# Two-layer compressed interaction network with an MLP head over gathered embeddings

A Trainium2 kernel in raw Bass, and a series of changes to it. Each change is traced through the code, then its result is given.

For each of 16 tiles of 128 samples, GpSimd gathers 39 embedding rows per sample into `emb`, TensorE transposes them into `ps_x`, ScalarE copies them to `x_stage`, and SyncE writes them to `x_dram` and reloads shifted views as `x_tiles` and `s_tiles`. VectorE forms pairwise products; some are used whole from a ring, and others are split into a high part by ScalarE and a low part by VectorE. TensorE accumulates layer 0 in `ps_0` and layer 1 in `ps_1`, for two halves of 8 dimensions per tile; ScalarE evacuates them with Relu and VectorE sums over dimensions into `feat_a` and `feat_b`. After the tiles, three matmul stages over chunks of 512 samples form the head. Each engine runs its own instruction stream, and counting semaphores order all of them.

## The inputs

The reference program's inputs, by name, type and shape:

~~~text
dense_ctx: float32 [2048, 16]
ids: int32 [2048, 39]
tbl_0: float32 [1000, 16]
tbl_1: float32 [1000, 16]
tbl_2: float32 [12500, 16]
tbl_3: float32 [1000, 16]
tbl_4: float32 [12500, 16]
tbl_5: float32 [1250, 16]
tbl_6: float32 [1000, 16]
tbl_7: float32 [12500, 16]
tbl_8: float32 [1000, 16]
tbl_9: float32 [125000, 16]
tbl_10: float32 [125000, 16]
tbl_11: float32 [12500, 16]
tbl_12: float32 [12500, 16]
tbl_13: float32 [125000, 16]
tbl_14: float32 [125000, 16]
tbl_15: float32 [125000, 16]
tbl_16: float32 [1250, 16]
tbl_17: float32 [1000, 16]
tbl_18: float32 [12500, 16]
tbl_19: float32 [12500, 16]
tbl_20: float32 [1000, 16]
tbl_21: float32 [1250, 16]
tbl_22: float32 [125000, 16]
tbl_23: float32 [1250, 16]
tbl_24: float32 [1250, 16]
tbl_25: float32 [12500, 16]
tbl_26: float32 [1000, 16]
tbl_27: float32 [125000, 16]
tbl_28: float32 [125000, 16]
tbl_29: float32 [1000, 16]
tbl_30: float32 [125000, 16]
tbl_31: float32 [125000, 16]
tbl_32: float32 [1250, 16]
tbl_33: float32 [1250, 16]
tbl_34: float32 [1000, 16]
tbl_35: float32 [125000, 16]
tbl_36: float32 [1000, 16]
tbl_37: float32 [125000, 16]
tbl_38: float32 [1000, 16]
W_top1: float32 [208, 512]
b_top1: float32 [512]
W_top2: float32 [512, 256]
b_top2: float32 [256]
W_top3: float32 [256, 1]
L0_rec_W0: float32 [128, 1521]
L0_rec_b0: float32 [128]
L0_rec_W1: float32 [128, 2496]
L0_rec_b1: float32 [128]
~~~

## The kernel

This version passes the check below.

~~~python
from collections import namedtuple
from contextlib import ExitStack
import concourse.bass as bass
import numpy as np
from concourse import mybir
F32 = mybir.dt.float32
F32R = mybir.dt.float32r
I32 = mybir.dt.int32
ALU = mybir.AluOpType
ACT = mybir.ActivationFunctionType
AX_X = mybir.AxisListType.X
P = 128
B, F, D = 2048, 39, 16
H1, OUT = 64, 128
TILES = B // P
HALVES = 2
DH = D // HALVES
COLS = P * DH
BANK = 512
NBANK = COLS // BANK
GROUPS = 3
P0 = GROUPS * F
SHIFT_BASE_STEP = [(0, 0), (35, 5), (4, 22), (0, 5), (28, 0)]
NX = len(SHIFT_BASE_STEP)
XROWS = max(b + s * (GROUPS - 1) for b, s in SHIFT_BASE_STEP) + F
XD = F * D
PIECES = -(-XD // P)
LAST_PIECE = XD - (PIECES - 1) * P
TAIL_PIECES = -(-(XROWS - 2 * F) * D // P)
assert 0 < TAIL_PIECES < PIECES
X_WRITES = 5
RY, RX, UY, VX = 4, 5, 16, 8
UNITS0 = [[(0, 2), (1, 2)], [(1, 4), (2, 4)], [(3, 4)], [(0, 1), (0, 3)]]
UNITS1 = [[(k, j), (k, j + 1)] for k in range(RX) for j in range(0, RY, 2)]
SPLIT_AT0, SPLIT_AT1 = (2,), (1, 3, 6, 8)
def steps_of(units, split_at):
    return [(units[n - 1] if n - 1 in split_at else None, unit)
            for n, unit in enumerate(units) if n not in split_at]
STEPS0, STEPS1 = steps_of(UNITS0, SPLIT_AT0), steps_of(UNITS1, SPLIT_AT1)
REDUCE_AT = 1
NPLAIN, NSPLIT = 3, 2
AHEAD = 1
HID1, HID2 = 512, 256
M1, M2 = HID1 // P, HID2 // P
QB = B // BANK
TILES_PER_Q = TILES // QB
Count = namedtuple("Count", "units plains splits")
def size(steps):
    splits = sum(split is not None for split, _ in steps)
    return Count(len(steps) + splits, len(steps), splits)
def plus(*counts):
    return Count(*(sum(column) for column in zip(*counts)))
def split_units(steps):
    found, formed = [], 0
    for split, _ in steps:
        if split is not None:
            found.append((formed + 1, split))
        formed += 1 if split is None else 2
    return found
C0, C1 = size(STEPS0), size(STEPS1)
PROLOGUE = Count(0, 0, 0)
L0_ODD = C0
L1_EVEN = plus(C0, C0)
L0_EVEN = L1_LAST = plus(C0, C0, C1)
L1_ODD = plus(C0, C0, C1, C0)
PER_TILE = plus(C0, C0, C1, C1)
assert PER_TILE.plains % NPLAIN == 0 and PER_TILE.splits % NSPLIT == 0
def before(i, turn):
    return Count(*(i * per + at for per, at in zip(PER_TILE, turn)))
def products_of(steps, split):
    return sorted(pair for step in steps for pair in (step[0] if split else step[1]) or ())
PLAIN0, SPLIT0 = products_of(STEPS0, False), products_of(STEPS0, True)
PLAIN1, SPLIT1 = products_of(STEPS1, False), products_of(STEPS1, True)
def interaction_kernel(nc, *, dense_t, ids, tables, w0_plain, w0_split, b0, w1_plain, w1_split, b1,
                       wt1, bt1, wt2, bt2, wt3, ident, out):
    with ExitStack() as ctx:
        def sb(name, shape, dt=F32):
            return ctx.enter_context(nc.sbuf_tensor(name, shape, dt))
        def ps(name, shape):
            return ctx.enter_context(nc.psum_tensor(name, shape, F32))
        def sem(name):
            return ctx.enter_context(nc.semaphore(name))
        x_dram = nc.dram_tensor("x_rows", [TILES, 2 * XD + TAIL_PIECES * P, P], F32, kind="Internal").ap()
        y_dram = nc.dram_tensor("y_rows", [TILES, HALVES, H1, COLS], F32, kind="Internal").ap()
        ident_sb = sb("ident_sb", [P, P])
        ids_now = sb("ids_now", [P, F], I32)
        emb = sb("emb", [P, F * D])
        x_stage = sb("x_stage", [P, PIECES, P])
        x_tiles = sb("x_tiles", [P0, NX, COLS])
        s_tiles = sb("s_tiles", [P, HALVES, RX, COLS])
        t_tiles = sb("t_tiles", [P, HALVES, RY, COLS])
        plain_ring = sb("plain_ring", [P, NPLAIN, 2, COLS])
        split_whole = sb("split_whole", [P, 2, COLS])
        high_ring = sb("high_ring", [P, NSPLIT, 2, COLS], F32R)
        low_ring = sb("low_ring", [P, NSPLIT, 2, COLS], F32R)
        l0_out = sb("l0_out", [P, DH + 1, P])
        l1_out = sb("l1_out", [P, DH + 1, P])
        l0_cols = l0_out[:, 0:DH, :].rearrange("p d b -> p (d b)")
        l1_cols = l1_out[:, 0:DH, :].rearrange("p d b -> p (d b)")
        w0_sb = sb("w0_sb", [P0, len(PLAIN0), OUT])
        w0_high = sb("w0_high", [P0, len(SPLIT0), OUT], F32R)
        w0_low = sb("w0_low", [P0, len(SPLIT0), OUT], F32R)
        w1_sb = sb("w1_sb", [P, len(PLAIN1), OUT])
        w1_high = sb("w1_high", [P, len(SPLIT1), OUT], F32R)
        w1_low = sb("w1_low", [P, len(SPLIT1), OUT], F32R)
        b0_sb = sb("b0_sb", [P, 1])
        b1_sb = sb("b1_sb", [P, 1])
        feat_a = sb("feat_a", [P, B])
        feat_b = sb("feat_b", [P, B])
        wt3_sb = sb("wt3_sb", [P, M2])
        bt1_sb = sb("bt1_sb", [P, M1])
        bt2_sb = sb("bt2_sb", [P, M2])
        w0_plain_in = plain_ring[0:P0, 0, :, :].rearrange("p a c -> p (a c)")[:, 0:2 * len(PLAIN0) * OUT]
        w0_plain_in = w0_plain_in.rearrange("p (o n c) -> p o n c", o=2, c=OUT)
        w0_split_in = plain_ring[0:P0, 1, :, :].rearrange("p a c -> p (a c)")[:, 0:2 * len(SPLIT0) * OUT]
        w0_split_in = w0_split_in.rearrange("p (o n c) -> p o n c", o=2, c=OUT)
        w1_split_in = l1_cols[:, 0:len(SPLIT1) * OUT]
        w1_split_in = w1_split_in.rearrange("p (n c) -> p n c", c=OUT)
        wt1_sb = s_tiles[:, 0, 0, :].rearrange("p (a c) -> p a c", c=HID1)
        wt2_sb = s_tiles[:, 0, 1, :].rearrange("p (a c) -> p a c", c=HID2)
        h1_sb = plain_ring[:, 0:2].rearrange("p b m (q c) -> p b (m q) c", c=BANK)
        h2_sb = split_whole[:].rearrange("p b (m c) -> p b m c", c=BANK)
        y_sb = feat_b[0:1, :]
        ps_x = ps("ps_x", [P, HALVES * COLS])
        ps_0 = ps("ps_0", [P, COLS])
        ps_1 = ps("ps_1", [P, COLS])
        head_banks = [acc[:, q * BANK:(q + 1) * BANK]
                      for acc in (ps_x[:, 0:COLS], ps_x[:, COLS:], ps_0, ps_1) for q in range(2)]
        consts_in = sem("consts_in")
        ids_in = sem("ids_in")
        gathered = sem("gathered")
        gather_begun = sem("gather_begun")
        transpose_begun = sem("transpose_begun")
        weights_summed = sem("weights_summed")
        weights_high = sem("weights_high")
        weights_split = sem("weights_split")
        feat_zeroed = sem("feat_zeroed")
        dense_in = sem("dense_in")
        x_transposed = sem("x_transposed")
        x_staged = sem("x_staged")
        x_written = sem("x_written")
        x_loaded = [sem(f"x_loaded{j}") for j in range(NX)]
        s_loaded = [[sem(f"s_loaded{h}_{k}") for k in range(RX)] for h in range(HALVES)]
        t_loaded = [[sem(f"t_loaded{h}_{j}") for j in range(RY)] for h in range(HALVES)]
        y_written = [sem(f"y_written{h}") for h in range(HALVES)]
        units_formed = sem("units_formed")
        highs_formed = sem("highs_formed")
        lows_formed = sem("lows_formed")
        plains_used = sem("plains_used")
        splits_used = sem("splits_used")
        l0_evacuated = sem("l0_evacuated")
        l1_evacuated = sem("l1_evacuated")
        reduced0 = sem("reduced0")
        reduced1 = sem("reduced1")
        head_weights_in = sem("head_weights_in")
        h1_summed = sem("h1_summed")
        h1_ready = sem("h1_ready")
        h2_summed = sem("h2_summed")
        h2_ready = sem("h2_ready")
        y_summed = sem("y_summed")
        y_ready = sem("y_ready")
        y_out = sem("y_out")
        consts = ((ident_sb, ident), (w0_plain_in, w0_plain), (w0_split_in, w0_split), (b0_sb, b0),
                  (w1_split_in, w1_split), (w1_sb, w1_plain), (b1_sb, b1), (wt3_sb, wt3), (bt1_sb, bt1),
                  (bt2_sb, bt2))
        CONSTS_LANDED = 16 * len(consts)
        block = ctx.enter_context(nc.Block())
        def x_view(i, h, j):
            base, step = SHIFT_BASE_STEP[j]
            rows = x_dram[i]
            return bass.AP(rows.tensor, rows.offset + base * (D * P) + h * COLS,
                           [[D * P, F], [step * D * P, GROUPS], [1, COLS]])
        def s_view(i, h, k):
            rows = x_dram[i]
            return bass.AP(rows.tensor, rows.offset + k * (D * P) + h * COLS,
                           [[0, UY], [RX * D * P, VX], [1, COLS]])
        def t_view(i, h, j):
            rows = y_dram[i, h]
            return bass.AP(rows.tensor, rows.offset + j * COLS, [[RY * COLS, UY], [0, VX], [1, COLS]])
        @block.sync
        def _(sp):
            for dst, src in consts:
                sp.dma_start(dst[:], src).then_inc(consts_in, 16)
            sp.wait_ge(feat_zeroed, 1)
            sp.dma_start(feat_b[0:D, :], dense_t).then_inc(dense_in, 16)
            def write_x(i):
                sp.wait_ge(x_staged, i + 1)
                def write(line, first, count, lines=P):
                    to = x_dram[i, line:line + (count - 1) * P + lines].rearrange("(t p) b -> p t b", p=lines)
                    sp.dma_start(to, x_stage[0:lines, first:first + count, :]).then_inc(x_written, 16)
                for copy in range(2):
                    write(copy * XD, 0, PIECES - 1)
                    write(copy * XD + (PIECES - 1) * P, PIECES - 1, 1, LAST_PIECE)
                write(2 * XD, 0, TAIL_PIECES)
            def load_x(i, h, last_use=None):
                written = i * (16 * X_WRITES) + 16 * X_WRITES
                if last_use is not None:
                    sp.wait_ge(units_formed, last_use)
                sp.wait_ge(x_written, written)
                for j in (2, 0, 1, 4, 3):
                    sp.dma_start(x_tiles[:, j, :], x_view(i, h, j)).then_inc(x_loaded[j], 16)
            def load_s(i, h, turn=None):
                for k in range(RX):
                    if turn is not None:
                        sp.wait_ge(units_formed, turn.units + 2 * (k + 1))
                    sp.dma_start(s_tiles[:, h, k, :], s_view(i, h, k)).then_inc(s_loaded[h][k], 16)
            def write_y(i, h):
                sp.wait_ge(l0_evacuated, 2 * i + h + 1)
                sp.dma_start(y_dram[i, h], l0_cols[0:H1, :]).then_inc(y_written[h], 16)
            def load_t(i, h):
                sp.wait_ge(y_written[h], 16 * (i + 1))
                for j in range(RY):
                    sp.dma_start(t_tiles[:, h, j, :], t_view(i, h, j)).then_inc(t_loaded[h][j], 16)
            write_x(0)
            load_x(0, 0)
            load_s(0, 0)
            load_x(0, 1, C0.units)
            write_y(0, 0)
            load_t(0, 0)
            load_s(0, 1)
            write_y(0, 1)
            load_t(0, 1)
            with sp.Fori(0, TILES - 1) as i:
                write_x(i + 1)
                load_x(i + 1, 0, before(i, L1_EVEN).units)
                load_s(i + 1, 0, before(i, L1_EVEN))
                write_y(i + 1, 0)
                load_t(i + 1, 0)
                load_x(i + 1, 1, before(i, L1_ODD).units)
                load_s(i + 1, 1, before(i, L1_ODD))
                write_y(i + 1, 1)
                load_t(i + 1, 1)
            sp.wait_ge(units_formed, before(TILES - 1, L1_LAST).units)
            sp.dma_start(wt1_sb, wt1).then_inc(head_weights_in, 16)
            sp.dma_start(wt2_sb, wt2).then_inc(head_weights_in, 16)
            sp.wait_ge(y_ready, QB)
            sp.dma_start(out.rearrange("b o -> o b"), y_sb).then_inc(y_out, 16)
            sp.wait_ge(y_out, 16)
        @block.gpsimd
        def _(pool):
            def gather(i):
                pool.dma_start(ids_now[:], ids[i]).then_inc(ids_in, 16)
                pool.wait_ge(ids_in, (i + 1) * 16)
                pool.sem_inc(gather_begun, 1)
                for f in range(F):
                    nc.gpsimd.indirect_dma_start(
                        out=emb[:, f * D:(f + 1) * D], out_offset=None, in_=tables[f],
                        in_offset=bass.IndirectOffsetOnAxis(ap=ids_now[:, f:f + 1], axis=0),
                    ).then_inc(gathered, 16)
            gather(0)
            with pool.Fori(1, TILES) as i:
                pool.wait_ge(gathered, i * (16 * F))
                pool.wait_ge(x_transposed, i)
                gather(i)
        @block.tensor
        def _(pe):
            def transpose_x(i):
                pe.wait_ge(gathered, (i + 1) * (16 * F))
                pe.sem_inc(transpose_begun, 1)
                for t in range(PIECES):
                    lines = P if t < PIECES - 1 else LAST_PIECE
                    last = nc.tensor.transpose(ps_x[0:lines, t * P:(t + 1) * P], emb[:, t * P:t * P + lines],
                                               ident_sb[:])
                last.then_inc(x_transposed, 1)
            def plain(acc, unit, weights, order, slot, rows, first, last):
                for n, pair in enumerate(unit):
                    for q in range(COLS // BANK):
                        cols = slice(q * BANK, (q + 1) * BANK)
                        mm = nc.tensor.matmul(acc[:, cols], weights[:, order.index(pair), :],
                                              plain_ring[0:rows, slot, n, cols],
                                              start=(first and n == 0), stop=(last and n == len(unit) - 1))
                mm.then_inc(plains_used, 1)
            def split(acc, unit, high, low, order, slot, rows, last):
                for n, pair in enumerate(unit):
                    passes = ((high, high_ring), (low, high_ring), (high, low_ring))
                    for m, (weights, ring) in enumerate(passes):
                        for q in range(COLS // BANK):
                            cols = slice(q * BANK, (q + 1) * BANK)
                            mm = nc.tensor.matmul(acc[:, cols], weights[:, order.index(pair), :],
                                                  ring[0:rows, slot, n, cols], start=False,
                                                  stop=(last and n == len(unit) - 1 and m == 2))
                mm.then_inc(splits_used, 1)
            def layer(acc, steps, rows, weights, orders, done, turn):
                whole, high, low = weights
                plains = splits = units = 0
                for step, (split_unit, plain_unit) in enumerate(steps):
                    end = step == len(steps) - 1
                    units += 1 if split_unit is None else 2
                    pe.wait_ge(units_formed, done.units + units)
                    plain(acc, plain_unit, whole, orders[0], (turn.plains + plains) % NPLAIN, rows,
                          step == 0, end and split_unit is None)
                    plains += 1
                    if split_unit is not None:
                        pe.wait_ge(lows_formed, done.splits + (splits + 1))
                        split(acc, split_unit, high, low, orders[1], (turn.splits + splits) % NSPLIT, rows, end)
                        splits += 1
            def layer0(i, turn):
                layer(ps_0, STEPS0, P0, (w0_sb, w0_high, w0_low), (PLAIN0, SPLIT0), before(i, turn), turn)
            def layer1(i, turn):
                layer(ps_1, STEPS1, P, (w1_sb, w1_high, w1_low), (PLAIN1, SPLIT1), before(i, turn), turn)
            pe.wait_ge(consts_in, CONSTS_LANDED)
            transpose_x(0)
            pe.wait_ge(weights_split, 2)
            layer0(0, PROLOGUE)
            with pe.Fori(0, TILES - 1) as i:
                pe.wait_ge(l0_evacuated, i * HALVES + 1)
                layer0(i, L0_ODD)
                pe.wait_ge(x_staged, i + 1)
                transpose_x(i + 1)
                pe.wait_ge(l1_evacuated, i * HALVES + 1)
                layer1(i, L1_EVEN)
                pe.wait_ge(l0_evacuated, i * HALVES + 2)
                layer0(i, L0_EVEN)
                pe.wait_ge(l1_evacuated, i * HALVES + 2)
                layer1(i, L1_ODD)
            i = TILES - 1
            pe.wait_ge(l0_evacuated, i * HALVES + 1)
            layer0(i, L0_ODD)
            pe.wait_ge(l1_evacuated, i * HALVES + 1)
            layer1(i, L1_EVEN)
            pe.wait_ge(l1_evacuated, i * HALVES + 2)
            layer1(i, L1_LAST)
            def head1(q):
                cols = slice(q * BANK, (q + 1) * BANK)
                pe.wait_ge(reduced0, TILES_PER_Q * HALVES * (q + 1) + 1)
                pe.wait_ge(reduced1, TILES_PER_Q * HALVES * (q + 1) + 1)
                for m in range(M1):
                    if q > 0:
                        pe.wait_ge(h1_ready, M1 * (q - 1) + m + 1)
                    for kt, feat in enumerate((feat_a, feat_b)):
                        last = nc.tensor.matmul(head_banks[m], wt1_sb[:, kt, m * P:(m + 1) * P], feat[:, cols],
                                                start=(kt == 0), stop=(kt == 1))
                    last.then_inc(h1_summed, 1)
            def head2(q):
                pe.wait_ge(h1_ready, M1 * (q + 1))
                for m in range(M2):
                    if q > 0:
                        pe.wait_ge(h2_ready, M2 * (q - 1) + m + 1)
                    for kt in range(M1):
                        last = nc.tensor.matmul(head_banks[M1 + m], wt2_sb[:, kt, m * P:(m + 1) * P],
                                                h1_sb[:, q % 2, kt, :], start=(kt == 0), stop=(kt == M1 - 1))
                    last.then_inc(h2_summed, 1)
            def head3(q):
                pe.wait_ge(h2_ready, M2 * (q + 1))
                if q == 0:
                    pe.wait_ge(l1_evacuated, TILES * HALVES + 1)
                else:
                    pe.wait_ge(y_ready, q)
                for kt in range(M2):
                    last = nc.tensor.matmul(head_banks[M1 + M2][0:1, :], wt3_sb[:, kt:kt + 1],
                                            h2_sb[:, q % 2, kt, :], start=(kt == 0), stop=(kt == M2 - 1))
                last.then_inc(y_summed, 1)
            pe.wait_ge(dense_in, 16)
            pe.wait_ge(head_weights_in, 32)
            pe.wait_ge(x_staged, TILES)
            pe.wait_ge(l0_evacuated, TILES * HALVES)
            for q in range(QB + 2):
                if q < QB:
                    head1(q)
                if 1 <= q <= QB:
                    head2(q - 1)
                if q >= 2:
                    head3(q - 2)
        @block.scalar
        def _(act):
            def stage_x(i):
                act.wait_ge(x_transposed, i + 1)
                whole = (PIECES - 1) * P
                nc.scalar.activation(x_stage[:, 0:PIECES - 1, :].rearrange("p t b -> p (t b)"), ps_x[:, 0:whole],
                                     ACT.Copy)
                nc.scalar.activation(x_stage[0:LAST_PIECE, PIECES - 1, :], ps_x[0:LAST_PIECE, whole:whole + P],
                                     ACT.Copy).then_inc(x_staged, 1)
            def highs(steps, rows, i, turn, which):
                done = before(i, turn)
                for order, (formed, unit) in list(enumerate(split_units(steps)))[which]:
                    act.wait_ge(units_formed, done.units + formed)
                    if not isinstance(done.splits, int) or done.splits + order >= NSPLIT:
                        act.wait_ge(splits_used, done.splits + (order + 1 - NSPLIT))
                    nc.scalar.activation(high_ring[0:rows, (turn.splits + order) % NSPLIT, 0:len(unit), :],
                                         split_whole[0:rows, 0:len(unit), :], ACT.Copy).then_inc(highs_formed, 1)
            def highs0(i, turn):
                highs(STEPS0, P0, i, turn, slice(None))
            def highs1(i, turn, which):
                highs(STEPS1, P, i, turn, which)
            def evacuate0(i, turn):
                act.wait_ge(splits_used, before(i, turn).splits + C0.splits)
                nc.scalar.activation(l0_cols, ps_0[:], ACT.Relu, bias=b0_sb[:]).then_inc(l0_evacuated, 1)
            def evacuate1(i, turn):
                act.wait_ge(splits_used, before(i, turn).splits + C1.splits)
                nc.scalar.activation(l1_cols, ps_1[:], ACT.Relu, bias=b1_sb[:]).then_inc(l1_evacuated, 1)
            act.sem_inc(l1_evacuated, 1)
            act.wait_ge(consts_in, CONSTS_LANDED)
            nc.scalar.activation(w1_high[:], w1_split_in, ACT.Copy).then_inc(weights_high, 1)
            act.wait_ge(weights_summed, 2)
            nc.scalar.activation(w0_high[:], w0_split_in[:, 0, :, :], ACT.Copy).then_inc(weights_high, 1)
            stage_x(0)
            highs0(0, PROLOGUE)
            act.wait_ge(reduced0, 1)
            evacuate0(0, PROLOGUE)
            with act.Fori(0, TILES - 1) as i:
                highs0(i, L0_ODD)
                highs1(i, L1_EVEN, slice(0, AHEAD))
                act.wait_ge(y_written[0], (i + 1) * 16)
                act.wait_ge(reduced0, i * HALVES + 2)
                evacuate0(i, L0_ODD)
                act.wait_ge(x_written, (i + 1) * (16 * X_WRITES))
                stage_x(i + 1)
                highs1(i, L1_EVEN, slice(AHEAD, None))
                act.wait_ge(reduced1, i * HALVES + 1)
                evacuate1(i, L1_EVEN)
                highs0(i, L0_EVEN)
                highs1(i, L1_ODD, slice(0, AHEAD))
                act.wait_ge(y_written[1], (i + 1) * 16)
                act.wait_ge(reduced0, i * HALVES + 3)
                evacuate0(i, L0_EVEN)
                highs1(i, L1_ODD, slice(AHEAD, None))
                act.wait_ge(reduced1, i * HALVES + 2)
                evacuate1(i, L1_ODD)
            i = TILES - 1
            highs0(i, L0_ODD)
            highs1(i, L1_EVEN, slice(0, AHEAD))
            act.wait_ge(y_written[0], (i + 1) * 16)
            act.wait_ge(reduced0, i * HALVES + 2)
            evacuate0(i, L0_ODD)
            highs1(i, L1_EVEN, slice(AHEAD, None))
            act.wait_ge(reduced1, i * HALVES + 1)
            evacuate1(i, L1_EVEN)
            highs1(i, L1_LAST, slice(None))
            act.wait_ge(reduced1, i * HALVES + 2)
            evacuate1(i, L1_LAST)
            def take1(q):
                if q >= 2:
                    act.wait_ge(h2_summed, M2 * (q - 1))
                for m in range(M1):
                    act.wait_ge(h1_summed, M1 * q + m + 1)
                    nc.scalar.activation(h1_sb[:, q % 2, m, :], head_banks[m], ACT.Relu,
                                         bias=bt1_sb[:, m:m + 1]).then_inc(h1_ready, 1)
            def take2(q):
                if q >= 2:
                    act.wait_ge(y_summed, q - 1)
                for m in range(M2):
                    act.wait_ge(h2_summed, M2 * q + m + 1)
                    nc.scalar.activation(h2_sb[:, q % 2, m, :], head_banks[M1 + m], ACT.Relu,
                                         bias=bt2_sb[:, m:m + 1]).then_inc(h2_ready, 1)
            for q in range(QB + 1):
                if q < QB:
                    take1(q)
                if q >= 1:
                    take2(q - 1)
        @block.vector
        def _(dve):
            def form(out, unit, left, right, done):
                def operand(tiles, indices):
                    if len(set(indices)) == 1:
                        one = tiles[:, indices[0], :].unsqueeze(1)
                        return one if len(indices) == 1 else one.broadcast_to([one.shape[0], 2, COLS])
                    return tiles[:, indices[0]:indices[1] + 1:indices[1] - indices[0], :]
                nc.vector.tensor_tensor(out[:, 0:len(unit), :], operand(left, [a for a, _ in unit]),
                                        operand(right, [b for _, b in unit]), ALU.mult).then_inc(units_formed, 1)
            def layer(steps, rows, left, right, done, turn, arrived, between=()):
                plains = splits = 0
                for step, (split_unit, plain_unit) in enumerate(steps):
                    if split_unit is not None:
                        arrived(split_unit)
                        if not isinstance(done.splits, int) or done.splits + splits >= 1:
                            dve.wait_ge(lows_formed, done.splits + splits)
                        form(split_whole[0:rows], split_unit, left, right, done)
                    arrived(plain_unit)
                    if not isinstance(done.plains, int) or done.plains + plains >= NPLAIN:
                        dve.wait_ge(plains_used, done.plains + (plains + 1 - NPLAIN))
                    form(plain_ring[0:rows, (turn.plains + plains) % NPLAIN], plain_unit, left, right, done)
                    plains += 1
                    if split_unit is not None:
                        n = len(split_unit)
                        slot = (turn.splits + splits) % NSPLIT
                        splits += 1
                        dve.wait_ge(highs_formed, done.splits + splits)
                        nc.vector.tensor_tensor(low_ring[0:rows, slot, 0:n, :], split_whole[0:rows, 0:n, :],
                                                high_ring[0:rows, slot, 0:n, :].bitcast(F32),
                                                ALU.subtract).then_inc(lows_formed, 1)
                    if step >= REDUCE_AT and step - REDUCE_AT < len(between):
                        between[step - REDUCE_AT]()
            def layer0(i, turn, tile, h):
                waited = set()
                def arrived(unit):
                    for j in sorted({j for pair in unit for j in pair} - waited):
                        dve.wait_ge(x_loaded[j], (tile * HALVES + h + 1) * 16)
                        waited.add(j)
                layer(STEPS0, P0, x_tiles, x_tiles, before(i, turn), turn, arrived)
            def layer1(i, turn, h, between=()):
                waited = set()
                def arrived(unit):
                    for k, j in unit:
                        if ("s", k) not in waited:
                            dve.wait_ge(s_loaded[h][k], (i + 1) * 16)
                        if ("t", j) not in waited:
                            dve.wait_ge(t_loaded[h][j], (i + 1) * 16)
                        waited.update((("s", k), ("t", j)))
                layer(STEPS1, P, s_tiles[:, h], t_tiles[:, h], before(i, turn), turn, arrived, between)
            def reduce_dims(rows, result, i, h, start, done):
                if h == 0:
                    dve.wait_ge(done, i * HALVES + start)
                    rows, result = rows[:, 0:DH, :], rows[:, DH, :]
                else:
                    dve.wait_ge(done, i * HALVES + 1 + start)
                nc.vector.tensor_reduce(result, rows.rearrange("p d b -> p b d"), AX_X, ALU.add).then_inc(done, 1)
            def reduce0(i, h):
                dve.wait_ge(l0_evacuated, i * HALVES + h + 1)
                reduce_dims(l0_out[H1:P], feat_b[H1:P, bass.ds(i * P, P)], i, h, 1, reduced0)
            def reduce1(i, h):
                dve.wait_ge(l1_evacuated, i * HALVES + h + 2)
                reduce_dims(l1_out[:], feat_a[:, bass.ds(i * P, P)], i, h, 1, reduced1)
            nc.vector.memset(feat_b[0:H1, :], 0.0).then_inc(feat_zeroed, 1)
            dve.wait_ge(consts_in, CONSTS_LANDED)
            nc.vector.tensor_tensor(w0_sb[:], w0_plain_in[:, 0], w0_plain_in[:, 1], ALU.add).then_inc(weights_summed, 1)
            nc.vector.tensor_tensor(w0_split_in[:, 0], w0_split_in[:, 0], w0_split_in[:, 1],
                                    ALU.add).then_inc(weights_summed, 1)
            dve.wait_ge(weights_high, 1)
            nc.vector.tensor_tensor(w1_low[:], w1_split_in, w1_high[:].bitcast(F32), ALU.subtract)\
                .then_inc(weights_split, 1)
            dve.wait_ge(weights_high, 2)
            nc.vector.tensor_tensor(w0_low[:], w0_split_in[:, 0], w0_high[:].bitcast(F32), ALU.subtract)\
                .then_inc(weights_split, 1)
            dve.wait_ge(weights_split, 2)
            dve.sem_inc(reduced1, 1)
            dve.sem_inc(reduced0, 1)
            layer0(0, PROLOGUE, 0, 0)
            layer0(0, L0_ODD, 0, 1)
            reduce0(0, 0)
            layer1(0, L1_EVEN, 0, (lambda: reduce0(0, 1),))
            layer0(0, L0_EVEN, 1, 0)
            layer1(0, L1_ODD, 1, (lambda: reduce1(0, 0), lambda: reduce0(1, 0)))
            with dve.Fori(1, TILES - 1) as i:
                layer0(i, L0_ODD, i, 1)
                layer1(i, L1_EVEN, 0, (lambda: reduce1(i - 1, 1), lambda: reduce0(i, 1)))
                layer0(i, L0_EVEN, i + 1, 0)
                layer1(i, L1_ODD, 1, (lambda: reduce1(i, 0), lambda: reduce0(i + 1, 0)))
            i = TILES - 1
            layer0(i, L0_ODD, i, 1)
            layer1(i, L1_EVEN, 0, (lambda: reduce1(i - 1, 1), lambda: reduce0(i, 1)))
            layer1(i, L1_LAST, 1, (lambda: reduce1(i, 0),))
            reduce1(i, 1)
            for q in range(QB):
                dve.wait_ge(y_summed, q + 1)
                nc.vector.tensor_copy(y_sb[:, q * BANK:(q + 1) * BANK],
                                      head_banks[M1 + M2][0:1, :]).then_inc(y_ready, 1)
def shifts(j, r):
    base, step = SHIFT_BASE_STEP[j]
    return [(r + base + step * g) % F for g in range(GROUPS)]
def layer0_rows():
    pairs = PLAIN0 + SPLIT0
    forward = np.full((P0, len(pairs)), -1)
    backward = np.full((P0, len(pairs)), -1)
    seen = set()
    for n, (a, b) in enumerate(pairs):
        for r in range(F):
            for g, (h, m) in enumerate(zip(shifts(a, r), shifts(b, r))):
                if (min(h, m), max(h, m)) in seen:
                    continue
                seen.add((min(h, m), max(h, m)))
                forward[r * GROUPS + g, n] = h * F + m
                if h != m:
                    backward[r * GROUPS + g, n] = m * F + h
    assert len(seen) == F * (F + 1) // 2
    return forward, backward
def layer1_rows():
    pairs = PLAIN1 + SPLIT1
    place = np.full((P, len(pairs)), -1)
    for p in range(P):
        u, v = divmod(p, VX)
        for n, (k, j) in enumerate(pairs):
            if RX * v + k < F:
                place[p, n] = (RY * u + j) * F + RX * v + k
    return place
def rows_or_zero(w, place):
    laid = np.zeros(place.shape + (w.shape[0],), w.dtype)
    laid[place >= 0] = w.T[place[place >= 0]]
    return laid
def kernel(**inputs):
    import concourse.bacc as bacc
    from concourse.bass_utils import run_bass_kernel_spmd
    a = {name: np.asarray(x) for name, x in inputs.items()}
    forward, backward = layer0_rows()
    w0 = np.stack([rows_or_zero(a["L0_rec_W0"], place) for place in (forward, backward)], axis=1)
    w1 = rows_or_zero(a["L0_rec_W1"], layer1_rows())
    w_top1 = np.zeros((P, 2, HID1), a["W_top1"].dtype)
    w_top1[:, 0] = a["W_top1"][H1:H1 + OUT]
    w_top1[0:D, 1] = a["W_top1"][H1 + OUT:]
    w_top1[H1:, 1] = a["W_top1"][0:H1]
    arrays = {
        "dense_t": a["dense_ctx"].T,
        "ids": a["ids"].reshape(TILES, P, F),
        "w0_plain": w0[:, :, :len(PLAIN0)],
        "w0_split": w0[:, :, len(PLAIN0):],
        "b0": a["L0_rec_b0"].reshape(P, 1),
        "w1_plain": w1[:, :len(PLAIN1)],
        "w1_split": w1[:, len(PLAIN1):],
        "b1": a["L0_rec_b1"].reshape(P, 1),
        "wt1": w_top1,
        "bt1": a["b_top1"].reshape(M1, P).T,
        "wt2": a["W_top2"].reshape(M1, P, HID2).transpose(1, 0, 2),
        "bt2": a["b_top2"].reshape(M2, P).T,
        "wt3": a["W_top3"].reshape(M2, P).T,
        "ident": np.eye(P, dtype=np.float32),
    }
    arrays |= {f"tbl_{f}": a[f"tbl_{f}"] for f in range(F)}
    arrays = {f"in_{name}": np.ascontiguousarray(x) for name, x in arrays.items()}
    nc = bacc.Bacc("TRN2", target_bir_lowering=False, num_devices=1)
    aps = {name: nc.dram_tensor(name, x.shape, mybir.dt.from_np(x.dtype), kind="ExternalInput").ap()
           for name, x in arrays.items()}
    out = nc.dram_tensor("out_y", (B, 1), F32, kind="ExternalOutput").ap()
    names = ("dense_t", "ids", "w0_plain", "w0_split", "b0", "w1_plain", "w1_split", "b1", "wt1", "bt1", "wt2", "bt2", "wt3", "ident")
    interaction_kernel(nc, tables=[aps[f"in_tbl_{f}"] for f in range(F)], out=out,
                       **{name: aps[f"in_{name}"] for name in names})
    result = run_bass_kernel_spmd(nc, [arrays], core_ids=[0])
    return result.results[0]["out_y"]
~~~

## The check

Each version is built for the chip and then run in the instruction-level simulator with its race detector on. The run must end, and the outputs must be finite and agree with the reference within bounds. A version can fail by a data race (a PSUM bank conflict among them), a semaphore race, a deadlock, NaN or inf, wrong values, a read of memory that it has not written, or a refusal by the build. The simulator fills memory that was never written with NaN and refuses most reads of bytes that still belong to an earlier tile.

## Change 1, to the kernel above

~~~diff
--- before.py
+++ after.py
@@ -305,7 +305,7 @@
             with pe.Fori(0, TILES - 1) as i:
                 pe.wait_ge(l0_evacuated, i * HALVES + 1)
                 layer0(i, L0_ODD)
-                pe.wait_ge(x_staged, i + 1)
+                pe.wait_ge(x_staged, (i + 1) * HALVES)
                 transpose_x(i + 1)
                 pe.wait_ge(l1_evacuated, i * HALVES + 1)
                 layer1(i, L1_EVEN)
@@ -352,7 +352,7 @@
                 last.then_inc(y_summed, 1)
             pe.wait_ge(dense_in, 16)
             pe.wait_ge(head_weights_in, 32)
-            pe.wait_ge(x_staged, TILES)
+            pe.wait_ge(x_staged, TILES * HALVES)
             pe.wait_ge(l0_evacuated, TILES * HALVES)
             for q in range(QB + 2):
                 if q < QB:
~~~

The change makes TensorE wait for `x_staged` at `(i + 1) * HALVES` before `transpose_x(i + 1)`, and at `TILES * HALVES` before the head. Two things are to be checked: whether the increments that `stage_x` has made by then bring `x_staged` to the count awaited in the loop, and whether `x_staged` reaches `TILES * HALVES` by the time the head needs the banks of `ps_x`.

`x_staged` is raised in one place, `ACT.Copy).then_inc(x_staged, 1)` at the end of `stage_x`, so it grows by 1 per tile. ScalarE calls `stage_x(0)` before its loop and `stage_x(i + 1)` once per trip. On trip 0 TensorE finishes `layer0(i, L0_ODD)` and awaits `(i + 1) * HALVES` = 2, while `stage_x(0)` has supplied 1.

The second increment belongs to `stage_x(1)`, which opens with a wait for `x_transposed` at 2. `transpose_x(0)` brought that to 1, and its next increment is on the last transpose of `transpose_x(1)`, which stands behind TensorE's own wait. TensorE waits for ScalarE and ScalarE for TensorE. SyncE stops too, since `write_x(1)` needs `x_staged` at 2.

The head's wait asks for `TILES * HALVES` = 32. `stage_x` is called 1 + 15 = 16 times, so the count could end only at 16, and this wait is a second fault. TensorE meets the loop's wait first, on trip 0, and the kernel deadlocks there.

Verdict: it deadlocks.

Result: the version deadlocked.

~~~text
DeadlockException: Deadlock detected!
simulate(): machine quiescent with 9 timeline(s) still parked — deadlock:
  Core 0: ACT waits for PE, PE waits for ACT.
  The program has branches, so an instruction said to be still to come may never run.
  Core 0: ACT is stuck at I-1274 (Activation, kernel.py:369): x_transposed (Sem110) is 1 and must be >= 2. PE I-673 (Matmult, kernel.py:262) would add 1, but comes 6 instructions after I-1964, where PE is stuck.
  Core 0: PE is stuck at I-1964 (FusedRegOps, just before kernel.py:262): x_staged (Sem111) is 1 and must be >= 2. ACT I-1275 (Activation, kernel.py:371) would add 1, but comes 1 instruction after I-1274, where ACT is stuck.
[cut]
~~~

## Change 2, to the kernel above

~~~diff
--- before.py
+++ after.py
@@ -84,7 +84,8 @@
         y_dram = nc.dram_tensor("y_rows", [TILES, HALVES, H1, COLS], F32, kind="Internal").ap()
         ident_sb = sb("ident_sb", [P, P])
         ids_now = sb("ids_now", [P, F], I32)
-        emb = sb("emb", [P, F * D])
+        ids_1 = sb("ids_1", [P, F], I32)
+        emb = sb("emb", [P, XD])
         x_stage = sb("x_stage", [P, PIECES, P])
         x_tiles = sb("x_tiles", [P0, NX, COLS])
         s_tiles = sb("s_tiles", [P, HALVES, RX, COLS])
@@ -116,6 +117,7 @@
         w0_split_in = w0_split_in.rearrange("p (o n c) -> p o n c", o=2, c=OUT)
         w1_split_in = l1_cols[:, 0:len(SPLIT1) * OUT]
         w1_split_in = w1_split_in.rearrange("p (n c) -> p n c", c=OUT)
+        emb_1 = l1_cols[:, 0:XD]
         wt1_sb = s_tiles[:, 0, 0, :].rearrange("p (a c) -> p a c", c=HID1)
         wt2_sb = s_tiles[:, 0, 1, :].rearrange("p (a c) -> p a c", c=HID2)
         h1_sb = plain_ring[:, 0:2].rearrange("p b m (q c) -> p b (m q) c", c=BANK)
@@ -128,6 +130,7 @@
                       for acc in (ps_x[:, 0:COLS], ps_x[:, COLS:], ps_0, ps_1) for q in range(2)]
         consts_in = sem("consts_in")
         ids_in = sem("ids_in")
+        first_ids_in = [sem("ids_0_in"), sem("ids_1_in")]
         gathered = sem("gathered")
         gather_begun = sem("gather_begun")
         transpose_begun = sem("transpose_begun")
@@ -179,6 +182,8 @@
             return bass.AP(rows.tensor, rows.offset + j * COLS, [[RY * COLS, UY], [0, VX], [1, COLS]])
         @block.sync
         def _(sp):
+            for i, to in enumerate((ids_now, ids_1)):
+                sp.dma_start(to[:], ids[i]).then_inc(first_ids_in[i], 16)
             for dst, src in consts:
                 sp.dma_start(dst[:], src).then_inc(consts_in, 16)
             sp.wait_ge(feat_zeroed, 1)
@@ -238,28 +243,31 @@
             sp.wait_ge(y_out, 16)
         @block.gpsimd
         def _(pool):
-            def gather(i):
-                pool.dma_start(ids_now[:], ids[i]).then_inc(ids_in, 16)
-                pool.wait_ge(ids_in, (i + 1) * 16)
+            def gather(ids_of_tile, to):
                 pool.sem_inc(gather_begun, 1)
                 for f in range(F):
                     nc.gpsimd.indirect_dma_start(
-                        out=emb[:, f * D:(f + 1) * D], out_offset=None, in_=tables[f],
-                        in_offset=bass.IndirectOffsetOnAxis(ap=ids_now[:, f:f + 1], axis=0),
+                        out=to[:, f * D:(f + 1) * D], out_offset=None, in_=tables[f],
+                        in_offset=bass.IndirectOffsetOnAxis(ap=ids_of_tile[:, f:f + 1], axis=0),
                     ).then_inc(gathered, 16)
-            gather(0)
-            with pool.Fori(1, TILES) as i:
-                pool.wait_ge(gathered, i * (16 * F))
+            pool.wait_ge(first_ids_in[0], 16)
+            gather(ids_now, emb)
+            pool.wait_ge(first_ids_in[1], 16)
+            pool.wait_ge(weights_split, 2)
+            gather(ids_1, emb_1)
+            with pool.Fori(2, TILES) as i:
                 pool.wait_ge(x_transposed, i)
-                gather(i)
+                pool.dma_start(ids_now[:], ids[i]).then_inc(ids_in, 16)
+                pool.wait_ge(ids_in, (i - 1) * 16)
+                gather(ids_now, emb)
         @block.tensor
         def _(pe):
-            def transpose_x(i):
+            def transpose_x(i, rows=emb):
                 pe.wait_ge(gathered, (i + 1) * (16 * F))
                 pe.sem_inc(transpose_begun, 1)
                 for t in range(PIECES):
                     lines = P if t < PIECES - 1 else LAST_PIECE
-                    last = nc.tensor.transpose(ps_x[0:lines, t * P:(t + 1) * P], emb[:, t * P:t * P + lines],
+                    last = nc.tensor.transpose(ps_x[0:lines, t * P:(t + 1) * P], rows[:, t * P:t * P + lines],
                                                ident_sb[:])
                 last.then_inc(x_transposed, 1)
             def plain(acc, unit, weights, order, slot, rows, first, last):
@@ -302,17 +310,20 @@
             transpose_x(0)
             pe.wait_ge(weights_split, 2)
             layer0(0, PROLOGUE)
-            with pe.Fori(0, TILES - 1) as i:
+            def tile(i, next_rows=emb):
                 pe.wait_ge(l0_evacuated, i * HALVES + 1)
                 layer0(i, L0_ODD)
                 pe.wait_ge(x_staged, i + 1)
-                transpose_x(i + 1)
+                transpose_x(i + 1, next_rows)
                 pe.wait_ge(l1_evacuated, i * HALVES + 1)
                 layer1(i, L1_EVEN)
                 pe.wait_ge(l0_evacuated, i * HALVES + 2)
                 layer0(i, L0_EVEN)
                 pe.wait_ge(l1_evacuated, i * HALVES + 2)
                 layer1(i, L1_ODD)
+            tile(0, emb_1)
+            with pe.Fori(1, TILES - 1) as i:
+                tile(i)
             i = TILES - 1
             pe.wait_ge(l0_evacuated, i * HALVES + 1)
             layer0(i, L0_ODD)
~~~

The change loads the first two tiles' ids up front and gathers the second tile into `emb_1`, a view of `l1_cols`, without first waiting for the first gather. Two things are to be checked: whether the count of `gathered` awaited in `transpose_x(0)` proves that all of `emb` has landed, and whether `emb_1` is written and read only while `l1_cols` holds nothing else that is live.

Each `gather` issues 39 indirect DMAs, and each adds 16 to `gathered`: 624 per tile. `transpose_x(0)` awaits 624. After `gather(ids_now, emb)`, GpSimd waits for `first_ids_in[1]`, raised by a SyncE load, and for `weights_split`, raised by two VectorE subtracts that need only constants, VectorE's own sums of them and ScalarE's copies. Neither follows the first gather's data.

So 39 DMAs into `emb_1` can be in flight beside 39 into `emb`, all adding to `gathered`. The Trainium skill, "DMA: Bandwidth & Descriptors", states that a later DMA's early increments can fill a count meant for an earlier one. A value of 624 out of a possible 1248 can include increments for `emb_1` while columns of `emb` are missing, and TensorE then transposes columns that have not landed.

`w1_split_in` fills `l1_cols`, and its last read raises `weights_split`, awaited at 2 before `gather(ids_1, emb_1)`. `stage_x(1)` awaits `x_transposed` at 2 ahead of `evacuate1(0, L1_EVEN)`. The buffer's lifetime holds; the wait on `gathered` is a semaphore race.

Verdict: it fails with a semaphore race.

Result: the version failed with a semaphore race.

~~~text
SemaphoreRace: PE (I-703) waits for semaphore $104 gathered >= 624, which can be met by Pool (I-328) (incremented it to 16), Pool (I-331) (incremented it to 32), Pool (I-334) (incremented it to 48), Pool (I-337) (incremented it to 64), Pool (I-340) (incremented it to 80), Pool (I-343) (incremented it to 96), Pool (I-346) (incremented it to 112), Pool (I-349) (incremented it to 128), Pool (I-352) (incremented it to 144), Pool (I-355) (incremented it to 160), Pool (I-358) (incremented it to 176), Pool (I-361) (incremented it to 192), Pool (I-364) (incremented it to 208), Pool (I-367) (incremented it to 224), Pool (I-370) (incremented it to 240), Pool (I-373) (incremented it to 256), Pool (I-376) (incremented it to 272), Pool (I-379) (incremented it to 288), Pool (I-382) (incremented it to 304), Pool (I-385) (incremented it to 320), Pool (I-388) (incremented it to 336), Pool (I-391) (incremented it to 352), Pool (I-394) (incremented it to 368), Pool (I-397) (incremented it to 384), Pool (I-400) (incremented it to 400), Pool (I-403) (incremented it to 416), Pool (I-406) (incremented it to 432), Pool (I-409) (incremented it to 448), Pool (I-412) (incremented it to 464), Pool (I-415) (incremented it to 480), Pool (I-418) (incremented it to 496), Pool (I-421) (incremented it to 512), Po [cut]
~~~

## Change 3, to the kernel above

~~~diff
--- before.py
+++ after.py
@@ -84,7 +84,8 @@
         y_dram = nc.dram_tensor("y_rows", [TILES, HALVES, H1, COLS], F32, kind="Internal").ap()
         ident_sb = sb("ident_sb", [P, P])
         ids_now = sb("ids_now", [P, F], I32)
-        emb = sb("emb", [P, F * D])
+        ids_1 = sb("ids_1", [P, F], I32)
+        emb = sb("emb", [P, XD])
         x_stage = sb("x_stage", [P, PIECES, P])
         x_tiles = sb("x_tiles", [P0, NX, COLS])
         s_tiles = sb("s_tiles", [P, HALVES, RX, COLS])
@@ -116,6 +117,7 @@
         w0_split_in = w0_split_in.rearrange("p (o n c) -> p o n c", o=2, c=OUT)
         w1_split_in = l1_cols[:, 0:len(SPLIT1) * OUT]
         w1_split_in = w1_split_in.rearrange("p (n c) -> p n c", c=OUT)
+        emb_1 = l1_cols[:, 0:XD]
         wt1_sb = s_tiles[:, 0, 0, :].rearrange("p (a c) -> p a c", c=HID1)
         wt2_sb = s_tiles[:, 0, 1, :].rearrange("p (a c) -> p a c", c=HID2)
         h1_sb = plain_ring[:, 0:2].rearrange("p b m (q c) -> p b (m q) c", c=BANK)
@@ -128,7 +130,9 @@
                       for acc in (ps_x[:, 0:COLS], ps_x[:, COLS:], ps_0, ps_1) for q in range(2)]
         consts_in = sem("consts_in")
         ids_in = sem("ids_in")
+        first_ids_in = [sem("ids_0_in"), sem("ids_1_in")]
         gathered = sem("gathered")
+        gathered_1 = sem("gathered_1")
         gather_begun = sem("gather_begun")
         transpose_begun = sem("transpose_begun")
         weights_summed = sem("weights_summed")
@@ -179,6 +183,8 @@
             return bass.AP(rows.tensor, rows.offset + j * COLS, [[RY * COLS, UY], [0, VX], [1, COLS]])
         @block.sync
         def _(sp):
+            for i, to in enumerate((ids_now, ids_1)):
+                sp.dma_start(to[:], ids[i]).then_inc(first_ids_in[i], 16)
             for dst, src in consts:
                 sp.dma_start(dst[:], src).then_inc(consts_in, 16)
             sp.wait_ge(feat_zeroed, 1)
@@ -238,28 +244,30 @@
             sp.wait_ge(y_out, 16)
         @block.gpsimd
         def _(pool):
-            def gather(i):
-                pool.dma_start(ids_now[:], ids[i]).then_inc(ids_in, 16)
-                pool.wait_ge(ids_in, (i + 1) * 16)
+            def gather(ids_of_tile, to, done):
                 pool.sem_inc(gather_begun, 1)
                 for f in range(F):
                     nc.gpsimd.indirect_dma_start(
-                        out=emb[:, f * D:(f + 1) * D], out_offset=None, in_=tables[f],
-                        in_offset=bass.IndirectOffsetOnAxis(ap=ids_now[:, f:f + 1], axis=0),
-                    ).then_inc(gathered, 16)
-            gather(0)
-            with pool.Fori(1, TILES) as i:
-                pool.wait_ge(gathered, i * (16 * F))
+                        out=to[:, f * D:(f + 1) * D], out_offset=None, in_=tables[f],
+                        in_offset=bass.IndirectOffsetOnAxis(ap=ids_of_tile[:, f:f + 1], axis=0),
+                    ).then_inc(done, 16)
+            pool.wait_ge(first_ids_in[0], 16)
+            gather(ids_now, emb, gathered)
+            pool.wait_ge(first_ids_in[1], 16)
+            pool.wait_ge(weights_split, 2)
+            gather(ids_1, emb_1, gathered_1)
+            with pool.Fori(2, TILES) as i:
                 pool.wait_ge(x_transposed, i)
-                gather(i)
+                pool.dma_start(ids_now[:], ids[i]).then_inc(ids_in, 16)
+                pool.wait_ge(ids_in, (i - 1) * 16)
+                gather(ids_now, emb, gathered)
         @block.tensor
         def _(pe):
-            def transpose_x(i):
-                pe.wait_ge(gathered, (i + 1) * (16 * F))
+            def transpose_x(rows):
                 pe.sem_inc(transpose_begun, 1)
                 for t in range(PIECES):
                     lines = P if t < PIECES - 1 else LAST_PIECE
-                    last = nc.tensor.transpose(ps_x[0:lines, t * P:(t + 1) * P], emb[:, t * P:t * P + lines],
+                    last = nc.tensor.transpose(ps_x[0:lines, t * P:(t + 1) * P], rows[:, t * P:t * P + lines],
                                                ident_sb[:])
                 last.then_inc(x_transposed, 1)
             def plain(acc, unit, weights, order, slot, rows, first, last):
@@ -299,20 +307,25 @@
             def layer1(i, turn):
                 layer(ps_1, STEPS1, P, (w1_sb, w1_high, w1_low), (PLAIN1, SPLIT1), before(i, turn), turn)
             pe.wait_ge(consts_in, CONSTS_LANDED)
-            transpose_x(0)
+            pe.wait_ge(gathered, 16 * F)
+            transpose_x(emb)
             pe.wait_ge(weights_split, 2)
             layer0(0, PROLOGUE)
-            with pe.Fori(0, TILES - 1) as i:
+            def tile(i, next_rows, next_gathered, count):
                 pe.wait_ge(l0_evacuated, i * HALVES + 1)
                 layer0(i, L0_ODD)
                 pe.wait_ge(x_staged, i + 1)
-                transpose_x(i + 1)
+                pe.wait_ge(next_gathered, count)
+                transpose_x(next_rows)
                 pe.wait_ge(l1_evacuated, i * HALVES + 1)
                 layer1(i, L1_EVEN)
                 pe.wait_ge(l0_evacuated, i * HALVES + 2)
                 layer0(i, L0_EVEN)
                 pe.wait_ge(l1_evacuated, i * HALVES + 2)
                 layer1(i, L1_ODD)
+            tile(0, emb_1, gathered_1, 16 * F)
+            with pe.Fori(1, TILES - 1) as i:
+                tile(i, emb, gathered, (i + 1) * (16 * F))
             i = TILES - 1
             pe.wait_ge(l0_evacuated, i * HALVES + 1)
             layer0(i, L0_ODD)
~~~

The change loads the first two tiles' ids up front and gathers the second tile into `emb_1`, a view of `l1_cols`, under its own semaphore `gathered_1`. Two things are to be checked: whether each wait on `gathered` or `gathered_1` counts exactly the gathers behind the rows transposed next, and whether `emb_1` occupies `l1_cols` only between the last read of `w1_split_in` and the write in `evacuate1(0, L1_EVEN)`.

The first gather adds 39 × 16 = 624 to `gathered`, the second 624 to `gathered_1`. TensorE awaits 624 on the first before `transpose_x(emb)` and 624 on the second in `tile(0, emb_1, gathered_1, 16 * F)`. Tiles 2 to 15 add to `gathered` again, so trip `i` expects tile 0 and tiles 2 to `i + 1`: 1248 at trip 1, 15 × 624 = 9360 at trip 14, equal to `(i + 1) * (16 * F)`. Each such gather follows `pool.wait_ge(x_transposed, i)`, hence TensorE's wait for the previous total and its last read of `emb`. Every wait needs all increments issued so far to its semaphore.

`w1_split_in` is 8 × 128 = 1024 columns, all of `l1_cols`. The `w1_low` subtract waits for `w1_high` and then raises `weights_split`; the awaited 2 needs both subtracts, so both reads of `w1_split_in`, by ScalarE's copy and by the subtract, precede `gather(ids_1, emb_1, gathered_1)`.

TensorE's last transpose of `emb_1` brings `x_transposed` to 2. By the Trainium skill, "TensorE: Matmul & The Clock Gate", matmuls complete in program order. ScalarE awaits that 2 in `stage_x(1)`, ahead of `evacuate1(0, L1_EVEN)`, so `l1_cols` is rewritten only afterwards.

Verdict: it passes the check.

Result: the version passed the check.

## Change 4, on top of change 3

~~~diff
--- before.py
+++ after.py
@@ -171,20 +171,16 @@
         block = ctx.enter_context(nc.Block())
         def x_view(i, h, j):
             base, step = SHIFT_BASE_STEP[j]
-            rows = x_dram[i]
-            return bass.AP(rows.tensor, rows.offset + base * (D * P) + h * COLS,
-                           [[D * P, F], [step * D * P, GROUPS], [1, COLS]])
+            rows = x_dram[i, h]
+            return bass.AP(rows.tensor, rows.offset + base * COLS, [[COLS, F], [step * COLS, GROUPS], [1, COLS]])
         def s_view(i, h, k):
-            rows = x_dram[i]
-            return bass.AP(rows.tensor, rows.offset + k * (D * P) + h * COLS,
-                           [[0, UY], [RX * D * P, VX], [1, COLS]])
+            rows = x_dram[i, h]
+            return bass.AP(rows.tensor, rows.offset + k * COLS, [[0, UY], [RX * COLS, VX], [1, COLS]])
         def t_view(i, h, j):
             rows = y_dram[i, h]
             return bass.AP(rows.tensor, rows.offset + j * COLS, [[RY * COLS, UY], [0, VX], [1, COLS]])
         @block.sync
         def _(sp):
-            for i, to in enumerate((ids_now, ids_1)):
-                sp.dma_start(to[:], ids[i]).then_inc(first_ids_in[i], 16)
             for dst, src in consts:
                 sp.dma_start(dst[:], src).then_inc(consts_in, 16)
             sp.wait_ge(feat_zeroed, 1)
~~~

The change makes `x_view` and `s_view` index `x_dram[i, h]` with a row stride of `COLS`, and removes SyncE's loads of `ids_now` and `ids_1`. Two things are to be checked: whether both views address the elements that `write_x` stores for tile `i` and half `h`, and whether something still fills both id buffers and raises `first_ids_in` to the counts GpSimd awaits.

`write_x` stores one line of 128 elements per field and dimension, so a field takes `D * P` = 2048 elements and half `h` of it starts `h * COLS` = 1024 `h` in. `x_dram` has shape `[TILES, 2 * XD + TAIL_PIECES * P, P]`; `x_dram[i, h]` is therefore line `h`, 128 `h` elements into the tile, and a row stride of `COLS` is half a field. With `h` = 0, what should be field 1 starts at the second half of field 0. Both views address wrong elements.

GpSimd opens with `pool.wait_ge(first_ids_in[0], 16)`. The removed SyncE lines carried `.then_inc(first_ids_in[i], 16)` for both buffers. The id load that remains, `pool.dma_start(ids_now[:], ids[i]).then_inc(ids_in, 16)`, raises another semaphore and stands behind this wait, so the count stays at 0.

`gather(ids_now, emb, gathered)` is then never issued, and `gathered` stays at 0 against TensorE's 624. `stage_x(0)` lacks `x_transposed` 1, `write_x(0)` lacks `x_staged` 1, and VectorE lacks `x_loaded[0]` 16. SyncE stops ahead of `load_x(0, 0)`, the first use of a view, so the deadlock comes before any wrong element is read.

Verdict: it deadlocks.

Result: the version deadlocked.

~~~text
DeadlockException: Deadlock detected!
simulate(): machine quiescent with 8 timeline(s) still parked — deadlock:
  The program has branches, so an instruction said to be still to come may never run.
  Core 0: PL is stuck at I-323 (EventSemaphore, just before kernel.py:246): ids_0_in (Sem102) is 0 and must be >= 16. Nothing found on this core adds to it.
  Core 0: PE is stuck at I-701 (EventSemaphore, just before kernel.py:266): gathered (Sem104) is 0 and must be >= 624. PL I-326 (DMACopy, kernel.py:246) would add 16, but comes 2 instructions after I-323, where PL is stuck; 77 more instructions would add to it.
[cut]
~~~
